# Splitting the layer-norm reciprocal-root chain across two pipeline steps and moving the centring operations in the Vector engine's schedule

A Trainium2 kernel in raw Bass, reviewed for correctness before it was run.

## The reference

~~~python
import numpy as np
import jax
import jax.numpy as jnp
def _softmax(x, axis=-1):
    return jax.nn.softmax(x, axis=axis)
def _gelu(x):
    return jax.nn.gelu(x, approximate=True)
def _silu(x):
    return jax.nn.silu(x)
def _sigmoid(x):
    return jax.nn.sigmoid(x)
def _layernorm(x, axis=-1, eps=1e-05):
    m = jnp.mean(x, axis=axis, keepdims=True)
    v = jnp.var(x, axis=axis, keepdims=True)
    return (x - m) / jnp.sqrt(v + eps)
def _scatter_add(tgt, idx, src, axis=0):
    return tgt.at[idx].add(src)
def _segment_sum(src, seg, n):
    return jax.ops.segment_sum(src, seg, n)
kernel_name = 'mk_xattn_seq_d1_seqx_r4_006ec0'
def setup_inputs(seed: int=0):
    np.random.seed(seed)
    _w = jnp.asarray
    def _rec_inputs():
        import jax
        import jax.numpy as jnp
        _rk = jax.random.key(seed)
        x = -0.0002928 + 1 * jax.random.normal(jax.random.fold_in(_rk, 1), (16, 256, 256), jnp.float32)
        _lenS = 256 - jax.random.randint(jax.random.fold_in(_rk, 7), (16,), 0, max(1, 256 // 4) + 1, jnp.int32)
        _lenS2 = 77 - jax.random.randint(jax.random.fold_in(_rk, 8), (16,), 0, max(1, 77 // 4) + 1, jnp.int32)
        _ctx_1024P = jax.random.normal(jax.random.fold_in(_rk, 11), (16, 16, 256), jnp.float32)
        _ctx_1024c = jax.random.dirichlet(jax.random.fold_in(_rk, 511), 0.3 * jnp.ones((16,), jnp.float32), (16, 77))
        _ctx_1024t = jnp.einsum('bsk,bkd->bsd', _ctx_1024c, _ctx_1024P)
        _ctx_1024t = _ctx_1024t * jax.lax.rsqrt(jnp.mean(jnp.square(_ctx_1024t)) + 1e-12) * 0.953939
        ctx_1024 = -1.39393e-06 + 0.999914 * (_ctx_1024t + 0.3 * jax.random.normal(jax.random.fold_in(_rk, 611), (16, 77, 256), jnp.float32))
        return (x, ctx_1024)
    x, ctx_1024 = _rec_inputs()
    def _L0_xattn_setup():
        import jax, jax.numpy as jnp
        import numpy as np
        D_MODEL = 256
        N_HEADS = 16
        D_K = D_MODEL // N_HEADS
        LN_EPS = 1e-05
        def _attention(query, key_value, W_qkv, b_qkv, W_o, b_o, ln_gamma, ln_beta):
            B, Sq, _ = query.shape
            Skv = key_value.shape[1]
            Wq, Wk, Wv = (W_qkv[:D_MODEL], W_qkv[D_MODEL:2 * D_MODEL], W_qkv[2 * D_MODEL:])
            bq, bk, bv = (b_qkv[:D_MODEL], b_qkv[D_MODEL:2 * D_MODEL], b_qkv[2 * D_MODEL:])
            Q = (query @ Wq.T + bq).reshape(B, Sq, N_HEADS, D_K).transpose(0, 2, 1, 3)
            K = (key_value @ Wk.T + bk).reshape(B, Skv, N_HEADS, D_K).transpose(0, 2, 1, 3)
            V = (key_value @ Wv.T + bv).reshape(B, Skv, N_HEADS, D_K).transpose(0, 2, 1, 3)
            scores = jnp.einsum('bhqd,bhkd->bhqk', Q.astype(jnp.float32), K.astype(jnp.float32))
            scores = scores / np.sqrt(D_K)
            attn = jax.nn.softmax(scores, axis=-1)
            context = jnp.einsum('bhqk,bhkd->bhqd', attn, V.astype(jnp.float32)).astype(query.dtype)
            context = context.transpose(0, 2, 1, 3).reshape(B, Sq, D_MODEL)
            output = context @ W_o.T + b_o
            x = output + query
            mu = jnp.mean(x, axis=-1, keepdims=True)
            var = jnp.mean(jnp.square(x - mu), axis=-1, keepdims=True)
            return (x - mu) / jnp.sqrt(var + LN_EPS) * ln_gamma + ln_beta
        key = jax.random.key(seed)
        ks = jax.random.split(key, 8)
        B, Sq, Skv = (2, 512, 512)
        scale = 1.0 / np.sqrt(D_MODEL)
        return {'query': jax.random.normal(ks[0], (B, Sq, D_MODEL), dtype=jnp.float32), 'key_value': jax.random.normal(ks[1], (B, Skv, D_MODEL), dtype=jnp.float32), 'W_qkv': jax.random.normal(ks[2], (3 * D_MODEL, D_MODEL), dtype=jnp.float32) * scale, 'b_qkv': jax.random.normal(ks[3], (3 * D_MODEL,), dtype=jnp.float32) * 0.01, 'W_o': jax.random.normal(ks[4], (D_MODEL, D_MODEL), dtype=jnp.float32) * scale, 'b_o': jax.random.normal(ks[5], (D_MODEL,), dtype=jnp.float32) * 0.01, 'ln_gamma': jnp.ones((D_MODEL,), dtype=jnp.float32), 'ln_beta': jnp.zeros((D_MODEL,), dtype=jnp.float32)}
    _L0_xattn_all = _L0_xattn_setup()
    _L0_xattn_in = {k: v for k, v in _L0_xattn_all.items() if k in ('W_qkv', 'b_qkv', 'W_o', 'b_o', 'ln_gamma', 'ln_beta')}
    del _L0_xattn_all
    return {'x': x, 'ctx_1024': ctx_1024, 'L0_xattn_W_qkv': _L0_xattn_in['W_qkv'], 'L0_xattn_b_qkv': _L0_xattn_in['b_qkv'], 'L0_xattn_W_o': _L0_xattn_in['W_o'], 'L0_xattn_b_o': _L0_xattn_in['b_o'], 'L0_xattn_ln_gamma': _L0_xattn_in['ln_gamma'], 'L0_xattn_ln_beta': _L0_xattn_in['ln_beta']}
def reference(x, ctx_1024, L0_xattn_W_qkv, L0_xattn_b_qkv, L0_xattn_W_o, L0_xattn_b_o, L0_xattn_ln_gamma, L0_xattn_ln_beta):
    import jax
    import jax.numpy as jnp
    def _L0_xattn_ref(query, key_value, W_qkv, b_qkv, W_o, b_o, ln_gamma, ln_beta):
        import jax, jax.numpy as jnp
        import numpy as np
        D_MODEL = 256
        N_HEADS = 16
        D_K = D_MODEL // N_HEADS
        LN_EPS = 1e-05
        def _attention(query, key_value, W_qkv, b_qkv, W_o, b_o, ln_gamma, ln_beta):
            B, Sq, _ = query.shape
            Skv = key_value.shape[1]
            Wq, Wk, Wv = (W_qkv[:D_MODEL], W_qkv[D_MODEL:2 * D_MODEL], W_qkv[2 * D_MODEL:])
            bq, bk, bv = (b_qkv[:D_MODEL], b_qkv[D_MODEL:2 * D_MODEL], b_qkv[2 * D_MODEL:])
            Q = (query @ Wq.T + bq).reshape(B, Sq, N_HEADS, D_K).transpose(0, 2, 1, 3)
            K = (key_value @ Wk.T + bk).reshape(B, Skv, N_HEADS, D_K).transpose(0, 2, 1, 3)
            V = (key_value @ Wv.T + bv).reshape(B, Skv, N_HEADS, D_K).transpose(0, 2, 1, 3)
            scores = jnp.einsum('bhqd,bhkd->bhqk', Q.astype(jnp.float32), K.astype(jnp.float32))
            scores = scores / np.sqrt(D_K)
            attn = jax.nn.softmax(scores, axis=-1)
            context = jnp.einsum('bhqk,bhkd->bhqd', attn, V.astype(jnp.float32)).astype(query.dtype)
            context = context.transpose(0, 2, 1, 3).reshape(B, Sq, D_MODEL)
            output = context @ W_o.T + b_o
            x = output + query
            mu = jnp.mean(x, axis=-1, keepdims=True)
            var = jnp.mean(jnp.square(x - mu), axis=-1, keepdims=True)
            return (x - mu) / jnp.sqrt(var + LN_EPS) * ln_gamma + ln_beta
        return _attention(query, key_value, W_qkv, b_qkv, W_o, b_o, ln_gamma, ln_beta)
    x = _L0_xattn_ref(x, ctx_1024, L0_xattn_W_qkv, L0_xattn_b_qkv, L0_xattn_W_o, L0_xattn_b_o, L0_xattn_ln_gamma, L0_xattn_ln_beta)
    return x
_drawn_inputs = setup_inputs
def setup_inputs(seed=0):
    import zlib
    import numpy as np
    out = dict(_drawn_inputs(seed))
    spreads = {'L0_xattn_ln_gamma': (1.0, 0.2), 'L0_xattn_ln_beta': (0.0, 0.1)}
    factors = {'L0_xattn_b_qkv': 6.543, 'L0_xattn_b_o': 6.257}
    for name, (base, spread) in spreads.items():
        noise = np.random.default_rng([zlib.crc32(name.encode()), seed]).standard_normal(out[name].shape)
        drawn = base * np.exp(spread * noise) if base else spread * noise
        out[name] = jnp.asarray(drawn.astype(out[name].dtype))
    for name, factor in factors.items():
        out[name] = (out[name] * factor).astype(out[name].dtype)
    return out
~~~

## The kernel before

This version passed the check below.

Parts that the change does not touch are left out, as marked.

~~~python
import math
from contextlib import ExitStack
import concourse.bass as bass
from concourse import mybir
F32 = mybir.dt.float32
F32R = mybir.dt.float32r
BF16 = mybir.dt.bfloat16
FP16 = mybir.dt.float16
I32 = mybir.dt.int32
U32 = mybir.dt.uint32
ALU = mybir.AluOpType
ACT = mybir.ActivationFunctionType
AX = mybir.AxisListType
B, SQ, D, SKV, H = 16, 256, 256, 77, 16
DK = D // H
P = 128
HALVES = 2
HH = H // HALVES
KC = D // P
QT = SQ // P
PAIR = 2 * SQ
PACKED = HH * SKV
TILES = -(-PACKED // P)
WIDE = TILES * P
UNITS = HALVES * TILES // 2
DMAX_HEADS = HH // 2
DMAX = QT * HALVES * 2
VW = DK + 1
VP = 3
GROUP = 4
GROUPS = B // GROUP
GK = GROUP * SKV
KSLOTS = 4
PSLOTS = 4
P32SLOTS = 2
MROWS = 32
LOW_TILES = 3
LN_EPS = 1e-5
SCALE = 1.0 / math.sqrt(DK)
EXP_SHIFT = 10 * math.log(2.0)
NEWTON = 3
LOOP_STEPS = 4
LOOPS = 2
LOOP_FIRST = 4
LAST_STEP = B + 2
CHAIN = 3 + 3 * NEWTON
def segments():
    out = []
    for t in range(TILES):
        for h in range(HH):
            a, b = max(P * t, SKV * h), min(P * (t + 1), SKV * (h + 1))
            if a < b:
                out.append((t, h, a - P * t, a - SKV * h, b - a, len(out)))
    return out
SEGMENTS = segments()
NSEG = len(SEGMENTS)
class Step:
    def __init__(self, first, i=None):
        self.first, self.i = first, i
        s = first
        self.scores = 0 <= s < B
        self.maxima = -1 <= s < B - 1
        self.output = 0 <= s - 1 < B
        self.norm = 0 <= s - 2 < B
        self.store = 0 <= s - 3 < B
        self.project_q = s % 2 == 0 and 0 <= s <= B - 4
        self.split_x = s % 2 == 0 and 0 <= s <= B - 6
        self.load_k = s % 2 == 0 and 2 <= s <= B - 4
    def lin(self, a, c, by=1):
        v = (a * self.first + c) // by
        return v if self.i is None else self.i * (a * LOOP_STEPS // by) + v
    def wait(self, eng, sem, a, c, by=1):
        if (a * self.first + c) // by > (0 if self.i is None else -1):
            eng.wait_ge(sem, self.lin(a, c, by))
    def batch(self, tensor, back, axis):
        if self.i is None:
            return tensor[self.first - back] if axis == 0 else tensor[:, self.first - back]
        at = bass.ds(self.lin(1, -back), 1)
        return (tensor[at].squeeze(0) if axis == 0 else tensor[:, at].squeeze(1))
def all_steps(eng, emit):
    for s in range(LOOP_FIRST):
        emit(Step(s))
    with eng.Fori(0, LOOPS) as i:
        for k in range(LOOP_STEPS):
            emit(Step(LOOP_FIRST + k, i))
    for s in range(LOOP_FIRST + LOOPS * LOOP_STEPS, LAST_STEP + 1):
        emit(Step(s))
def cross_attention_kernel(nc, xT, x, cT, wqT, wkT, wvT, woT, bias_cols, bias_rows, ident,
                           minus_low, minus_high, out):
    ctx = ExitStack()
    with ctx:
        def sb(name, shape, dt, stack=ctx):
            return stack.enter_context(nc.sbuf_tensor(name, shape, dt))
        def sem(name):
            return ctx.enter_context(nc.semaphore(name))
# ... lines 96 to 110 left out
        rows_sb = sb("rows_sb", [P, 3 * D], F32)
        bo_sb, gamma_sb, beta_sb = (rows_sb[:, D * n:D * (n + 1)] for n in range(3))
        maxima = sb("maxima", [P, QT, MROWS], F32)
        shift, warm = sb("shift", [P, 1], F32), sb("warm", [P, 1], F32)
        recip = sb("recip", [P, HALVES, QT, HH], F32)
        stats = sb("stats", [P, QT, 6], F32)
        meanvar = sb("meanvar", [P, QT, 2], F32)
        rs_v, rs_y, rs_t = sb("rs_v", [P, QT], F32), sb("rs_y", [P, 2, QT], F32), sb("rs_t", [P, QT], F32)
        early = ExitStack()
        w_raw = sb("w_raw", [P, 4, KC, D], F32, early)
# ... lines 121 to 131 left out
        x_rows = sb("x_rows", [P, 2, QT, D], F32)
        result = sb("result", [P, 2, QT, D], F32)
        def bank(name, shape):
            return ctx.enter_context(nc.psum_tensor(name, shape, F32))
        ps_s = [bank(f"ps_s{n}", [P, 2, SQ]) for n in range(2)]
        ps_acc = [bank(f"ps_acc{n}", [P, 512]) for n in range(2)]
        ps_d = [bank(f"ps_d{n}", [P, 512]) for n in range(2)]
        ps_x = [bank(f"ps_x{n}", [P, 512]) for n in range(2)]
        ld_w = [sem(f"ld_w{n}") for n in range(4)]
        ld_c = [sem(f"ld_c{n}") for n in range(2)]
        ld_cols, ld_rows, ld_ident, ld_minus = sem("ld_cols"), sem("ld_rows"), sem("ld_ident"), sem("ld_minus")
        ld_xT = sem("ld_xT")
        ld_k = [sem(f"ld_k{n}") for n in range(2)]
        ld_v = [sem(f"ld_v{n}") for n in range(2)]
        ld_x = [sem(f"ld_x{n}") for n in range(2)]
        st_out = [sem(f"st_out{n}") for n in range(2)]
        cleared_k, cleared_v, cleared_parts, cleared_m = [sem(f"cleared_k{n}") for n in range(2)], sem("cleared_v"), sem("cleared_parts"), sem("cleared_m")
        minus_set, shift_set = sem("minus_set"), sem("shift_set")
        w_hi, w_lo = sem("w_hi"), sem("w_lo")
        c_hi, c_lo = sem("c_hi"), sem("c_lo")
        bo_done = sem("bo_done")
        pe_bo, pe_k, pe_v = sem("pe_bo"), sem("pe_k"), sem("pe_v")
        k_hi, k_lo = sem("k_hi"), sem("k_lo")
        v_hi, v_rest1, v_mid, v_low = sem("v_hi"), sem("v_rest1"), sem("v_mid"), sem("v_low")
        x_hi, x_lo = sem("x_hi"), sem("x_lo")
        pe_q, q_hi, q_lo_done = sem("pe_q"), sem("q_hi"), sem("q_lo_done")
        pe_d, max_done, pe_m, m_done = sem("pe_d"), sem("max_done"), sem("pe_m"), sem("m_done")
        pe_s, exp16, rest16 = sem("pe_s"), sem("exp16"), sem("rest16")
        pe_e, rec_done, norm_done = sem("pe_e"), sem("rec_done"), sem("norm_done")
        pe_t, ctx_hi, ctx_lo = sem("pe_t"), sem("ctx_hi"), sem("ctx_lo")
        pe_o, x_biased, y_done = sem("pe_o"), sem("x_biased"), sem("y_done")
        stats_done, var_done, newton = sem("stats_done"), sem("var_done"), sem("newton")
        centred, scaled, result_done, finished = sem("centred"), sem("scaled"), sem("result_done"), sem("finished")
        block = ctx.enter_context(nc.Block())
        xT_v = xT.rearrange("(k p) q -> p k q", p=P)
        cT_v = cT.rearrange("(k p) q -> p k q", p=P)
        x_v = x.rearrange("(b t p) d -> b p t d", p=P, t=QT)
        out_v = out.rearrange("(b t p) d -> b p t d", p=P, t=QT)
        WK, WV, WQ, WO = range(4)
        split_w = {WK: (wk_h, wk_l), WV: (wv_h, wv_l), WQ: (wq_h, wq_l), WO: (wo_h, wo_l)}
        V_TASKS = B // 2
        def context_turned(s, f):
            return (ps_d[0], 0) if s == B and f else (ps_x[0], f * SQ)
        low_rows, high_rows = slice(P - MROWS, P), slice(0, MROWS)
        low_cols, high_cols = LOW_TILES * P, PACKED - LOW_TILES * P
        v_batch = HALVES * NSEG * VP * VW
        stage = vblk_all[:, (B - 2) * v_batch:].bitcast(F32)
        stage_low = stage[low_rows, 0:HALVES * low_cols].rearrange("p (f c) -> p f c", f=HALVES)
        stage_high = stage[high_rows, 0:HALVES * high_cols].rearrange("p (f c) -> p f c", f=HALVES)
        @block.sync
        def _(sp):
            def load_weight(n, w):
                sp.dma_start(w_raw[:, n], w.rearrange("(k p) n -> p k n", p=P)).then_inc(ld_w[n], 16)
            def load_k(batch, slot):
                for h in range(HH):
                    rows = slice(DK * h, DK * (h + 1))
                    sp.dma_start(
                        kblk[rows, 2 * slot:2 * slot + 2, :, :, SKV * h:SKV * (h + 1)].rearrange("p b f l k -> p (b f l) k").bitcast(F32),
                        kT[rows, bass.ds(batch, 2)].rearrange("p b f l k -> p (b f l) k").bitcast(F32)).then_inc(ld_k[slot], 16)
            def load_v(part):
                sp.wait_ge(cleared_v, (1, 3)[part])
                for done in (v_hi, v_mid, v_low):
                    sp.wait_ge(done, V_TASKS // 2 * (part + 1))
                b0, b1 = HALVES * B // 2 * part, HALVES * B // 2 * (part + 1)
                src = vparts[:].rearrange("p b (f h) v w -> p (b f) h (v w)", h=HH)
                dst = vblk.rearrange("p b f n v w -> p (b f) n (v w)")
                for t, h, row, key, n, seg in SEGMENTS:
                    sp.dma_start(dst[row:row + n, b0:b1, seg], src[key:key + n, b0:b1, h]).then_inc(ld_v[part], 16)
            load_weight(WK, wkT)
            sp.dma_start(c_raw[:, 0], cT_v[:, :, 0:GK]).then_inc(ld_c[0], 16)
            load_weight(WV, wvT)
            load_weight(WQ, wqT)
            sp.dma_start(xT_raw[:], xT_v[:, :, 0:PAIR]).then_inc(ld_xT, 16)
            sp.dma_start(stage_low, minus_low).then_inc(ld_minus, 16)
            sp.dma_start(stage_high, minus_high).then_inc(ld_minus, 16)
            sp.dma_start(ident_sb[:], ident).then_inc(ld_ident, 16)
            load_weight(WO, woT)
            sp.dma_start(rows_sb[:], bias_rows.partition_broadcast(P)).then_inc(ld_rows, 16)
            sp.wait_ge(cleared_k[0], 1)
            sp.wait_ge(cleared_k[1], 1)
            sp.wait_ge(k_lo, HALVES)
            load_k(0, 0)
            sp.wait_ge(x_lo, 1)
# ... lines 215 to 218 left out
            def step(S):
# ... lines 220 to 230 left out
                if S.scores:
# ... lines 232 to 235 left out
                    sp.dma_start(x_rows[:, s % 2], S.batch(x_v, 0, 0)).then_inc(ld_x[s % 2], 16)
                if S.store:
                    if s < LAST_STEP:
                        S.wait(sp, result_done, 1, -2)
                    else:
                        sp.wait_ge(finished, QT)
                    sp.dma_start(S.batch(out_v, 3, 0), result[:, (s - 3) % 2]).then_inc(st_out[(s - 3) % 2], 16)
            all_steps(sp, step)
# ... lines 244 to 246 left out
        def _(pe):
            def mm(o, w, m, start, stop):
                return nc.tensor.matmul(o, w, m, start=start, stop=stop, skip_group_check=True)
            def three(o, w, m):
                for k in range(KC):
                    ins = chunk(o, w, m, k, k == 0)
                return ins
            def chunk(o, w, m, k, start):
                for a, b in ((0, 0), (0, 1), (1, 0)):
                    ins = mm(o, w(a, k), m(b, k), start and (a, b) == (0, 0), k == KC - 1 and (a, b) == (1, 0))
                return ins
            def project_k(g):
                pe.wait_ge(c_lo, g + 1)
                for f in range(HALVES):
                    if g == 2:
                        pe.wait_ge(q_lo_done, f + 1)
                    elif g:
                        pe.wait_ge(k_lo, HALVES * (g - 1) + f + 1)
                    three(ps_x[f][:, 0:GK], lambda a, k: (wk_h, wk_l)[a][:, k, f * P:(f + 1) * P],
                          lambda b, k: (c_h, c_l)[b][:, g % 2, k, :]).then_inc(pe_k, 1)
            def project_v(g, n):
                if g:
                    pe.wait_ge(v_rest1, 2 * g + n - 1)
                for j in range(2):
                    at = (2 * n + j) * SKV
                    ins = three(ps_acc[n][0:SKV, j * D:(j + 1) * D],
                                lambda a, k: (c_h, c_l)[a][:, g % 2, k, at:at + SKV],
                                lambda b, k: (wv_h, wv_l)[b][:, k, :])
                ins.then_inc(pe_v, 1)
            def project_q(f):
                three(ps_x[f][:], lambda a, k: (wq_h, wq_l)[a][:, k, f * P:(f + 1) * P],
                      lambda b, k: (xT_h, xT_l)[b][:, k, :]).then_inc(pe_q, 1)
            pe.wait_ge(w_lo, 1)
            project_k(0)
# ... lines 281 to 290 left out
            def step(S, between={}):
                s = S.first
                nb = s + 1
                def max_bank(j):
                    return ps_d[((DMAX + 1) * nb + j) % 2]
                def max_scores(j):
                    t, f, n = j // 4, j // 2 % 2, j % 2
# ... lines 298 to 302 left out
                    elif j == 1:
                        S.wait(pe, m_done, 1, 1)
                    else:
                        S.wait(pe, max_done, DMAX, DMAX + j - 1)
                    q0 = nb % 2 * SQ + t * P
# ... lines 308 to 315 left out
                def score_tile(u, n):
# ... lines 317 to 327 left out
                    cols = slice(s % 2 * SQ, (s % 2 + 1) * SQ)
                    q = (q_low if t < LOW_TILES else q_high)[s // 2 % 2][:, f, cols]
                    o = ps_s[(UNITS * s + u) % 2][:, n, :]
                    mm(o, kblk[:, s % KSLOTS, f, 0, tile], q, True, False)
                    mm(o, kblk[:, s % KSLOTS, f, 0, tile], q_lo[s // 2 % 2][:, f, cols], False, False)
                    ins = mm(o, kblk[:, s % KSLOTS, f, 1, tile], q, False, True)
                    if n == 1:
                        ins.then_inc(pe_s, 1)
                def weigh(u, n, back):
                    g = 2 * u + n
                    f, t = divmod(g, TILES)
                    slot = (UNITS * (s - back) + u) % PSLOTS
                    heads = [x[1] for x in SEGMENTS if x[0] == t]
                    s0 = [x[5] for x in SEGMENTS if x[0] == t][0]
                    if n == 0:
                        S.wait(pe, rest16, UNITS, u + 1 - UNITS * back)
                    if t == 0:
                        S.wait(pe, norm_done, HALVES, f + 1 - HALVES * (back + 1))
                    if g == 0:
                        if s == LOOP_FIRST - 1:
# ... lines 348 to 351 left out
                    for qt in range(QT):
                        at = (qt * HH + heads[0]) * VW
                        o = ps_acc[f][:, at:at + len(heads) * VW].rearrange("p (n w) -> p n w", w=VW)
                        for j, (p, v) in enumerate(((p_h, 0), (p_h, 1), (p_h, 2), (p_l, 0), (p_l, 1))):
                            ins = mm(o, p[:, slot, n, qt * P:(qt + 1) * P],
                                     S.batch(vblk, back, 1)[:, f, s0:s0 + len(heads), v, :],
                                     t == 0 and qt == 0 and j == 0, t == TILES - 1 and qt == QT - 1 and j == 4)
                    if n == 1:
                        ins.then_inc(pe_e, 1)
                def turn_context(*halves):
                    S.wait(pe, norm_done, HALVES, halves[-1] - 1)
                    if S.project_q:
                        S.wait(pe, q_lo_done, 1, 3)
                    else:
                        S.wait(pe, ctx_lo, 1, -1)
                    for f in halves:
# ... lines 368 to 372 left out
                def project_out(*halves):
                    S.wait(pe, ctx_lo, 1, halves[-1] if s == B else 0)
                    if S.project_q:
                        S.wait(pe, q_lo_done, 1, 4)
                    else:
                        S.wait(pe, y_done, 1, -1)
                    if s == 1:
                        pe.wait_ge(w_lo, 4)
                    for qt in range(QT):
                        for k in halves:
                            ins = chunk(ps_x[1][:, qt * D:(qt + 1) * D],
                                        lambda a, k: (ctx_h, ctx_l)[a][:, k, qt * P:(qt + 1) * P],
                                        lambda b, k: (wo_h, wo_l)[b][:, k, :], k,
                                        k == 0 and (qt == 0 or len(halves) == HALVES))
                    if HALVES - 1 in halves:
                        ins.then_inc(pe_o, 1)
                def next_q(f):
                    if s == 0:
                        pe.wait_ge(k_lo, HALVES * (GROUPS - 1) + f + 1)
                    if f == 0:
                        S.wait(pe, x_lo, 1, 4, by=2)
                        S.wait(pe, ctx_lo, 1, -1)
                    else:
                        S.wait(pe, y_done, 1, -1)
                    project_q(f)
                tasks = {(0, 0): 0, (0, 1): 1, (1, 0): 2, (1, 1): 3, (2, 0): 4, (2, 1): 5, (3, 0): 6, (3, 1): 7,
                         (4, 1): DMAX}
                for u in range(UNITS):
                    for part in range(4):
                        if part < 2 and S.scores:
                            score_tile(u, part)
                        if part >= 2 and u < 2 and S.output:
                            weigh(u + 3, part - 2, 1)
                        if part >= 2 and u >= 2 and S.scores:
                            weigh(u - 2, part - 2, 0)
                        if (u, part) == (3, 1) and S.output and s < B:
                            turn_context(0, 1)
                        if (u, part) in tasks and S.maxima:
                            j = tasks[u, part]
                            max_scores(j) if j < DMAX else turn_maxima()
                    if u < 2 and S.project_q:
                        next_q(u)
                    if u == 4 and S.output and s < B:
                        project_out(0, 1)
                    if u in between:
# ... lines 418 to 430 left out
            project_v(1, 1)
            step(Step(-1), {0: project_bias, 1: lambda: project_k(2), 2: lambda: project_v(2, 0),
                            3: lambda: project_v(2, 1)})
            project_k(3)
            project_v(3, 0)
# ... lines 436 to 438 left out
        def _(act):
            copy, add = ACT.Copy, ACT.Identity
            weights = list(split_w.items())
            def load_context(g):
# ... lines 443 to 456 left out
            def key_hi(g):
                for f in range(HALVES):
                    act.wait_ge(pe_k, HALVES * g + f + 1)
                    nc.scalar.activation(kT[:, GROUP * g:GROUP * (g + 1), f, 0, :],
                                         ps_x[f][:, 0:GK].rearrange("p (b k) -> p b k", k=SKV), add,
                                         bias=bk_sb[:, f:f + 1]).then_inc(k_hi, 1)
            def value_part(v, part):
                return vparts[:, 2 * v:2 * v + 2, :, part, 0:DK].rearrange("p b h w -> p (b h) w")
            def value_hi(v):
                act.wait_ge(pe_v, v + 1)
# ... lines 467 to 472 left out
            def query_hi(f, slot):
                nc.scalar.activation(q_low[slot][:, f], ps_x[f][:], add, bias=bq_sb[:, f:f + 1])
                nc.scalar.activation(q_high[slot][:, f], ps_x[f][:], add, bias=bq_sb[:, f:f + 1]).then_inc(q_hi, 1)
            def split_x():
                nc.scalar.activation(xT_h[:], xT_raw[:], copy).then_inc(x_hi, 1)
# ... lines 478 to 497 left out
            def step(S):
# ... lines 499 to 509 left out
                def context_hi_part(*halves):
                    f, n = halves[0], len(halves)
                    S.wait(act, pe_t, 1, f if s == B else 0)
                    S.wait(act, pe_o, 1, -1)
                    bank, at = context_turned(s, f)
                    nc.scalar.activation(ctx_h[:, f:f + n], bank[:, at:at + n * SQ].rearrange("p (f q) -> p f q", q=SQ),
                                         copy).then_inc(ctx_hi, 1)
                def write_maxima():
# ... lines 518 to 522 left out
                    m = ps_d[((DMAX + 1) * nb + DMAX) % 2][0:MROWS, 0:SQ].unsqueeze(1).broadcast_to([MROWS, HALVES, SQ])
                    nc.scalar.activation(q_low[nb // 2 % 2][low_rows, :, cols], m, add, bias=shift[low_rows, 0:1])
                    nc.scalar.activation(q_high[nb // 2 % 2][high_rows, :, cols], m, add,
                                         bias=shift[high_rows, 0:1]).then_inc(m_done, 1)
                for u in range(UNITS):
# ... lines 528 to 533 left out
                    if u < HALVES and S.project_q:
                        S.wait(act, pe_q, 1, 3 + u)
                        S.wait(act, pe_s, UNITS, 0)
                        query_hi(u, (s // 2 + 1) % 2)
                    if u == 1 and S.store and s < LAST_STEP:
                        S.wait(act, newton, CHAIN, -2 * CHAIN)
                        S.wait(act, centred, QT, -2 * QT)
                        for t in range(QT):
                            r = result[:, (s - 3) % 2, t]
                            nc.scalar.activation(r, r, copy, scale=rs_y[:, (s - 3) % 2, t:t + 1]).then_inc(scaled, 1)
                    if s == B and u == 0:
                        context_hi_part(0)
                        context_hi_part(1)
                    if u == 3 and S.output and s < B:
                        context_hi_part(0, 1)
                    if u == 3 and S.split_x:
# ... lines 550 to 574 left out
        def _(dve):
            weights = list(split_w.items())
            v_ = nc.vector
            def lo(out_, whole, hi):
                return v_.tensor_tensor(out_, whole, hi.bitcast(F32), ALU.subtract)
            def lo_biased(out_, whole, bias, hi):
                return v_.scalar_tensor_tensor(out_, whole, bias, hi.bitcast(F32), ALU.add, ALU.subtract)
            v_.memset(shift[:], -EXP_SHIFT / SCALE).then_inc(shift_set, 1)
            v_.memset(kblk[:, 0].bitcast(F32), 0.0).then_inc(cleared_k[0], 1)
            v_.memset(maxima[:], 0.0).then_inc(cleared_m, 1)
            def weight_lo(n):
                w, (hi, low) = weights[n]
# ... lines 587 to 597 left out
            def value_part(v, part):
                return vparts[:, 2 * v:2 * v + 2, :, part, 0:DK].rearrange("p b h w -> p (b h) w")
            def value_rest(v):
                dve.wait_ge(v_hi, v + 1)
                if v >= 2:
                    dve.wait_ge(v_low, v - 1)
                v_.tensor_tensor(vrest[:, v % 2].rearrange("p b (h w) -> p (b h) w", w=DK),
                                 ps_acc[v % 2][0:SKV, :].rearrange("p (n w) -> p n w", w=DK),
                                 value_part(v, 0), ALU.subtract).then_inc(v_rest1, 1)
# ... lines 607 to 610 left out
            def set_minus():
                dve.wait_ge(cleared_k[0], 1)
                dve.wait_ge(cleared_k[1], 2)
                dve.wait_ge(ld_minus, 32)
                v_.tensor_copy(kblk[low_rows, :, :, 1, 0:low_cols],
                               stage_low.unsqueeze(1).broadcast_to([MROWS, KSLOTS, HALVES, low_cols])).then_inc(minus_set, 1)
                v_.tensor_copy(kblk[high_rows, :, :, 1, low_cols:PACKED],
                               stage_high.unsqueeze(1).broadcast_to([MROWS, KSLOTS, HALVES, high_cols])).then_inc(minus_set, 1)
            weight_lo(0)
# ... lines 620 to 635 left out
            def step(S, between={}):
                s = S.first
                def accumulated(f):
                    return ps_acc[f][:, 0:QT * HH * VW].rearrange("p (t h w) -> p t h w", t=QT, w=VW)
                def max_of(j):
                    t, f, n = j // 4, j // 2 % 2, j % 2
                    S.wait(dve, pe_d, DMAX, DMAX + j + 1)
                    if j == 0:
                        S.wait(dve, pe_m, 1, 1)
                    h0 = f * HH + n * DMAX_HEADS
                    v_.tensor_reduce(maxima[:, t, h0:h0 + DMAX_HEADS],
                                     ps_d[((DMAX + 1) * (s + 1) + j) % 2][:, 0:DMAX_HEADS * SKV]
                                     .rearrange("p (h k) -> p h k", k=SKV), AX.X, ALU.max).then_inc(max_done, 1)
                    if j in between:
                        between[j]()
                def denominators(f):
                    S.wait(dve, pe_e, UNITS, 0 if f else UNITS // 2 + 1 - UNITS)
                    v_.reciprocal(recip[:, f], accumulated(f)[:, :, :, DK]).then_inc(rec_done, 1)
                def normalize(f):
                    S.wait(dve, rec_done, HALVES, f + 1 - HALVES)
                    if f == 0:
                        S.wait(dve, pe_t, 1, -1)
                    v_.tensor_tensor(ctx_n[:, :, f * P:(f + 1) * P].rearrange("p t (h w) -> p t h w", w=DK),
                                     accumulated(f)[:, :, :, 0:DK],
                                     recip[:, f].unsqueeze(3).broadcast_to([P, QT, HH, DK]),
                                     ALU.mult).then_inc(norm_done, 1)
                def bias_x():
                    slot = (s - 1) % 2
                    S.wait(dve, ld_x[slot], 8, 8 - 8 * slot)
                    v_.tensor_tensor(x_rows[:, slot], x_rows[:, slot], bo_sb.unsqueeze(1).broadcast_to([P, QT, D]),
                                     ALU.add).then_inc(x_biased, 1)
                def residual():
                    S.wait(dve, pe_o, 1, -1)
                    S.wait(dve, x_biased, 1, -1)
                    S.wait(dve, centred, QT, -2 * QT)
                    v_.tensor_tensor(y[:].rearrange("p t d -> p (t d)"), ps_x[1][:],
                                     x_rows[:, s % 2].rearrange("p t d -> p (t d)"), ALU.add).then_inc(y_done, 1)
                    S.wait(dve, y_done, 1, -1)
                def statistics(t):
                    v_.bn_stats(stats[:, t], y[:, t]).then_inc(stats_done, 1)
                def aggregate():
                    for t in range(QT):
                        v_.bn_aggr(meanvar[:, t], stats[:, t]).then_inc(var_done, 1)
                root = rs_y[:, s % 2]
                guess = [
                    lambda: v_.tensor_scalar(rs_v[:], meanvar[:, :, 1], LN_EPS, None, ALU.add),
                    lambda: v_.tensor_scalar(rs_t[:].bitcast(I32), rs_v[:].bitcast(I32), 1, None,
                                             ALU.logical_shift_right),
                    lambda: v_.tensor_scalar(root.bitcast(I32), rs_t[:].bitcast(I32), -1.0, float(0x5F3759DF),
                                             ALU.mult, ALU.add)]
                newton_step = [
                    lambda: v_.scalar_tensor_tensor(rs_t[:], root, -0.5, root, ALU.mult, ALU.mult),
                    lambda: v_.tensor_tensor(rs_t[:], rs_t[:], rs_v[:], ALU.mult),
                    lambda: v_.scalar_tensor_tensor(root, rs_t[:], 1.5, root, ALU.add, ALU.mult)]
                chain = guess + NEWTON * newton_step
                def small(n):
                    if n == 0:
                        S.wait(dve, var_done, QT, -QT)
                    else:
                        S.wait(dve, newton, CHAIN, n - 2 * CHAIN)
                    if n == 2:
                        S.wait(dve, scaled, QT, -3 * QT)
                    chain[n]().then_inc(newton, 1)
                def centre(t):
                    o = s % 2
                    if t == 0:
                        S.wait(dve, st_out[o], 8, -16 - 8 * o)
                    v_.scalar_tensor_tensor(result[:, o, t], y[:, t], meanvar[:, t, 0:1], gamma_sb,
                                            ALU.subtract, ALU.mult).then_inc(centred, 1)
                def context_lo_part(*halves):
                    f, n = halves[0], len(halves)
                    S.wait(dve, ctx_hi, 1, f if s == B else 0)
                    S.wait(dve, pe_o, 1, -1)
                    bank, at = context_turned(s, f)
                    lo(ctx_l[:, f:f + n], bank[:, at:at + n * SQ].rearrange("p (f q) -> p f q", q=SQ),
                       ctx_h[:, f:f + n]).then_inc(ctx_lo, 1)
                def queries(f):
                    S.wait(dve, q_hi, 1, 3 + f)
                    query_lo(f, (s // 2 + 1) % 2)
                def when(on, *what):
                    if on:
                        for fn, *args in what:
                            fn(*args)
                when(S.output, (denominators, 0))
                when(S.maxima, (max_of, 0))
                when(S.output, (normalize, 0))
                when(S.maxima, (max_of, 1))
                when(S.norm, (residual,))
                when(s == B, (denominators, 1), (normalize, 1), (context_lo_part, 0))
                when(S.maxima, (max_of, 2))
                when(S.norm, (statistics, 0))
                when(S.project_q, (queries, 0))
                when(S.maxima, (max_of, 3))
                when(s == B, (context_lo_part, 1))
                when(S.norm, (statistics, 1))
                when(S.output and s < B, (denominators, 1))
                when(s == B - 1, (bias_x,))
                if S.norm:
                    S.wait(dve, stats_done, QT, -QT)
                when(S.maxima, (max_of, 4))
                when(S.norm, (aggregate,))
                when(S.output and s < B, (normalize, 1))
                when(S.norm, (small, 0))
                when(S.project_q, (queries, 1))
                when(S.norm, (small, 1))
                when(S.maxima, (max_of, 5))
                when(S.norm, (small, 2))
                when(S.maxima, (max_of, 6))
                when(S.norm, (small, 3))
                when(S.norm, (small, 4))
                when(S.maxima, (max_of, 7))
                when(S.norm, (small, 5))
                if S.split_x:
                    when(S.norm, (centre, 0), (small, 6), (centre, 1))
                    when(S.output and s < B, (context_lo_part, 0, 1))
                    when(S.norm, (small, 7))
                    S.wait(dve, x_hi, 1, 6, by=2)
                    split_x()
                    when(S.norm, *((small, n) for n in range(8, CHAIN)))
                else:
                    when(S.output and s < B, (context_lo_part, 0, 1))
                    when(S.norm, (small, 6), (centre, 0), (small, 7), (centre, 1))
                    when(S.norm, *((small, n) for n in range(8, CHAIN)))
                if s == LAST_STEP - 1:
                    dve.wait_ge(newton, CHAIN * B)
                    for t in range(QT):
                        r = result[:, (B - 1) % 2, t]
                        v_.scalar_tensor_tensor(r, r, root[:, t:t + 1], beta_sb, ALU.mult, ALU.add).then_inc(finished, 1)
            def values(g):
                value_rest(2 * g)
                value_rest(2 * g + 1)
            def output_bias():
                dve.wait_ge(ld_rows, 16)
                dve.wait_ge(pe_bo, 1)
                v_.tensor_tensor(bo_sb, ps_s[1][:, 0, :], bo_sb, ALU.add).then_inc(bo_done, 1)
            def split_second_x():
                dve.wait_ge(x_hi, 2)
                split_x()
            step(Step(-1), {1: lambda: context_lo(2), 3: lambda: (value_rest(3), context_lo(3)),
                            5: split_second_x, 7: lambda: key_lo(2)})
            values(2)
            weight_lo(3)
            output_bias()
            key_lo(3)
            values(3)
            all_steps(dve, step)
        @block.gpsimd
        def _(pool):
            g_ = nc.gpsimd
            g_.memset(kblk[:, 1].bitcast(F32), 0.0).then_inc(cleared_k[1], 1)
            g_.memset(kblk[:, 2:KSLOTS].bitcast(F32), 0.0).then_inc(cleared_k[1], 1)
            g_.memset(vparts[:, :, :, 0, DK:VW], 1.0).then_inc(cleared_parts, 1)
            g_.memset(vparts[:, :, :, 1:VP, DK:VW], 0.0).then_inc(cleared_parts, 1)
            words = vblk_all[:].bitcast(U32)
            staged = (B - 2) * v_batch // 2
            def value_low(v):
                pool.wait_ge(v_mid, v + 1)
                g_.tensor_tensor(vparts[:, 2 * v:2 * v + 2, :, 2, 0:DK].rearrange("p b h w -> p (b h) w"),
                                 vrest[:, v % 2].rearrange("p b (h w) -> p (b h) w", w=DK),
                                 vparts[:, 2 * v:2 * v + 2, :, 1, 0:DK].rearrange("p b h w -> p (b h) w"),
                                 ALU.subtract).then_inc(v_low, 1)
            half = B // 2 * v_batch // 2
            g_.memset(words[:, 0:half], 0).then_inc(cleared_v, 1)
            for v in range(3):
                value_low(v)
            g_.memset(words[:, half:staged], 0).then_inc(cleared_v, 1)
            value_low(3)
            pool.wait_ge(minus_set, 2)
            g_.memset(words[:, staged:], 0).then_inc(cleared_v, 1)
            for v in range(4, V_TASKS - 2):
                value_low(v)
            def step(S):
                s = S.first
                for u in range(UNITS):
# ... lines 810 to 816 left out
                    if s == 0 and u in (2, 3):
                        value_low(V_TASKS - 4 + u)
                    if u == (2 if s < B - 1 else 4) and S.store and s < LAST_STEP:
                        r = result[:, (s - 3) % 2]
                        S.wait(pool, scaled, QT, -2 * QT)
                        g_.tensor_tensor(r, r, beta_sb.unsqueeze(1).broadcast_to([P, QT, D]),
                                         ALU.add).then_inc(result_done, 1)
                    if u == 3 and S.output and s != B - 1:
                        slot = (s - 1) % 2
                        xr = x_rows[:, slot]
                        S.wait(pool, ld_x[slot], 8, 8 - 8 * slot)
                        if s == 1:
                            pool.wait_ge(bo_done, 1)
                        g_.tensor_tensor(xr, xr, bo_sb.unsqueeze(1).broadcast_to([P, QT, D]), ALU.add).then_inc(x_biased, 1)
            all_steps(pool, step)
def kernel(x, ctx_1024, L0_xattn_W_qkv, L0_xattn_b_qkv, L0_xattn_W_o, L0_xattn_b_o, L0_xattn_ln_gamma,
# ... lines 833 to 853 left out
    ins = [nc.dram_tensor(f"in_{k}", list(a.shape), F32, kind="ExternalInput").ap() for k, a in arrays.items()]
    out = nc.dram_tensor("out_dram", [B * SQ, D], F32, kind="ExternalOutput").ap()
    cross_attention_kernel(nc, *ins, out)
    r = run_bass_kernel_spmd(nc, [{f"in_{k}": a for k, a in arrays.items()}], core_ids=[0])
    return r.results[0]["out_dram"].reshape(B, SQ, D)
~~~

## The change

The twelve small dependent Vector operations that compute each batch's reciprocal standard deviation no longer all run in one step. In an ordinary step the first eight run, and the last four are spread through the start of the next step, between larger operations, so that their latency is hidden. The centring of the rows moves earlier to fill gaps in the chain. The final steps use their own split (six, then all twelve), so the tail drains sooner.

~~~diff
--- before.py
+++ after.py
@@ -43,8 +43,9 @@
 LOOPS = 2
 LOOP_FIRST = 4
 LAST_STEP = B + 2
 CHAIN = 3 + 3 * NEWTON
+KEPT = 8
 def segments():
     out = []
     for t in range(TILES):
         for h in range(HH):
@@ -169,8 +170,10 @@
         out_v = out.rearrange("(b t p) d -> b p t d", p=P, t=QT)
         WK, WV, WQ, WO = range(4)
         split_w = {WK: (wk_h, wk_l), WV: (wv_h, wv_l), WQ: (wq_h, wq_l), WO: (wo_h, wo_l)}
         V_TASKS = B // 2
+        def kept(s):
+            return CHAIN if s == LAST_STEP - 1 else 6 if s == B else KEPT
         def context_turned(s, f):
             return (ps_d[0], 0) if s == B and f else (ps_x[0], f * SQ)
         low_rows, high_rows = slice(P - MROWS, P), slice(0, MROWS)
         low_cols, high_cols = LOW_TILES * P, PACKED - LOW_TILES * P
@@ -675,28 +678,32 @@
                     v_.bn_stats(stats[:, t], y[:, t]).then_inc(stats_done, 1)
                 def aggregate():
                     for t in range(QT):
                         v_.bn_aggr(meanvar[:, t], stats[:, t]).then_inc(var_done, 1)
-                root = rs_y[:, s % 2]
-                guess = [
-                    lambda: v_.tensor_scalar(rs_v[:], meanvar[:, :, 1], LN_EPS, None, ALU.add),
-                    lambda: v_.tensor_scalar(rs_t[:].bitcast(I32), rs_v[:].bitcast(I32), 1, None,
-                                             ALU.logical_shift_right),
-                    lambda: v_.tensor_scalar(root.bitcast(I32), rs_t[:].bitcast(I32), -1.0, float(0x5F3759DF),
-                                             ALU.mult, ALU.add)]
-                newton_step = [
-                    lambda: v_.scalar_tensor_tensor(rs_t[:], root, -0.5, root, ALU.mult, ALU.mult),
-                    lambda: v_.tensor_tensor(rs_t[:], rs_t[:], rs_v[:], ALU.mult),
-                    lambda: v_.scalar_tensor_tensor(root, rs_t[:], 1.5, root, ALU.add, ALU.mult)]
-                chain = guess + NEWTON * newton_step
-                def small(n):
+                def chain(root):
+                    guess = [
+                        lambda: v_.tensor_scalar(rs_v[:], meanvar[:, :, 1], LN_EPS, None, ALU.add),
+                        lambda: v_.tensor_scalar(rs_t[:].bitcast(I32), rs_v[:].bitcast(I32), 1, None,
+                                                 ALU.logical_shift_right),
+                        lambda: v_.tensor_scalar(root.bitcast(I32), rs_t[:].bitcast(I32), -1.0, float(0x5F3759DF),
+                                                 ALU.mult, ALU.add)]
+                    newton_step = [
+                        lambda: v_.scalar_tensor_tensor(rs_t[:], root, -0.5, root, ALU.mult, ALU.mult),
+                        lambda: v_.tensor_tensor(rs_t[:], rs_t[:], rs_v[:], ALU.mult),
+                        lambda: v_.scalar_tensor_tensor(root, rs_t[:], 1.5, root, ALU.add, ALU.mult)]
+                    return guess + NEWTON * newton_step
+                def small(n, back=2):
                     if n == 0:
                         S.wait(dve, var_done, QT, -QT)
                     else:
-                        S.wait(dve, newton, CHAIN, n - 2 * CHAIN)
+                        S.wait(dve, newton, CHAIN, n - back * CHAIN)
                     if n == 2:
                         S.wait(dve, scaled, QT, -3 * QT)
-                    chain[n]().then_inc(newton, 1)
+                    chain(rs_y[:, (s - back) % 2])[n]().then_inc(newton, 1)
+                late = [n for n in range(kept(s - 1), CHAIN)] if S.store and s < LAST_STEP else []
+                def rest():
+                    if late:
+                        small(late.pop(0), 3)
                 def centre(t):
                     o = s % 2
                     if t == 0:
                         S.wait(dve, st_out[o], 8, -16 - 8 * o)
@@ -715,16 +722,22 @@
                 def when(on, *what):
                     if on:
                         for fn, *args in what:
                             fn(*args)
+                rest()
                 when(S.output, (denominators, 0))
+                rest()
                 when(S.maxima, (max_of, 0))
+                rest()
                 when(S.output, (normalize, 0))
+                rest()
                 when(S.maxima, (max_of, 1))
                 when(S.norm, (residual,))
+                rest()
                 when(s == B, (denominators, 1), (normalize, 1), (context_lo_part, 0))
                 when(S.maxima, (max_of, 2))
                 when(S.norm, (statistics, 0))
+                rest()
                 when(S.project_q, (queries, 0))
                 when(S.maxima, (max_of, 3))
                 when(s == B, (context_lo_part, 1))
                 when(S.norm, (statistics, 1))
@@ -734,34 +747,33 @@
                     S.wait(dve, stats_done, QT, -QT)
                 when(S.maxima, (max_of, 4))
                 when(S.norm, (aggregate,))
                 when(S.output and s < B, (normalize, 1))
+                when(s > B and S.norm, (centre, 0), (rest,), (centre, 1))
                 when(S.norm, (small, 0))
                 when(S.project_q, (queries, 1))
                 when(S.norm, (small, 1))
                 when(S.maxima, (max_of, 5))
                 when(S.norm, (small, 2))
                 when(S.maxima, (max_of, 6))
                 when(S.norm, (small, 3))
+                when(s <= B and S.norm, (centre, 0))
                 when(S.norm, (small, 4))
                 when(S.maxima, (max_of, 7))
                 when(S.norm, (small, 5))
+                when(s <= B and S.norm, (centre, 1))
+                when(S.output and s < B, (context_lo_part, 0, 1))
+                when(S.norm and kept(s) > 6, (small, 6))
                 if S.split_x:
-                    when(S.norm, (centre, 0), (small, 6), (centre, 1))
-                    when(S.output and s < B, (context_lo_part, 0, 1))
-                    when(S.norm, (small, 7))
                     S.wait(dve, x_hi, 1, 6, by=2)
                     split_x()
-                    when(S.norm, *((small, n) for n in range(8, CHAIN)))
-                else:
-                    when(S.output and s < B, (context_lo_part, 0, 1))
-                    when(S.norm, (small, 6), (centre, 0), (small, 7), (centre, 1))
-                    when(S.norm, *((small, n) for n in range(8, CHAIN)))
+                when(S.norm, *((small, n) for n in range(7, kept(s))))
                 if s == LAST_STEP - 1:
                     dve.wait_ge(newton, CHAIN * B)
                     for t in range(QT):
                         r = result[:, (B - 1) % 2, t]
-                        v_.scalar_tensor_tensor(r, r, root[:, t:t + 1], beta_sb, ALU.mult, ALU.add).then_inc(finished, 1)
+                        v_.scalar_tensor_tensor(r, r, rs_y[:, (B - 1) % 2, t:t + 1], beta_sb, ALU.mult,
+                                                ALU.add).then_inc(finished, 1)
             def values(g):
                 value_rest(2 * g)
                 value_rest(2 * g + 1)
             def output_bias():
~~~

## The check

The check is the build for the chip, then a run in the instruction-level simulator with its race detector on. The run must end, and the outputs must be finite and agree with the reference within bounds. The ways it can end:

A. it passes
B. a data race: two accesses to the same memory (SBUF, PSUM or DRAM) that nothing orders, a PSUM bank conflict among them
C. a semaphore race: a wait that different increments can meet, or an increment or clear that is not ordered with a wait and can change what the wait sees
D. deadlock or hang: instructions wait on each other for ever, whether the build finds the cycle, the simulator stops, or the run times out
E. NaN or inf turns up in an output or on the way
F. wrong values: finite, but they differ from the reference by more than the check allows
G. a read of memory that was never written or still holds another tile's data, or an access out of bounds
H. the build refuses the kernel: no space, an operand or instruction that the hardware rules do not allow, or a check of the builder such as low-precision accumulation
I. the chip stops the program with an error

## The review, before the run

**Chain counts.** `kept(s)` is 8 for s=2..15, 6 for s=16 and 12 for s=17.
- `late` at step s is `range(kept(s - 1), CHAIN)`: four items for s=3..16, six for s=17 and none at 18.
- Six `rest()` calls precede `aggregate`, so every late item is issued before `small(0)` of the same step.
- `newton` therefore still rises batch by batch, 12 each. The late wait is 12s+n−36 = 12(s−3)+n, which is right. In the loop it advances by 48 per trip. `newton >= CHAIN * B` = 192 is reached.

**rs_v, rs_t, rs_y.**
- `small(0)` overwrites `rs_v`. Its last reader, n=10, has been waited for by n=11.
- `small(1)` overwrites `rs_t` after a `newton` wait that covers the previous n=11.
- Root slots: `(s - back) % 2` gives batch b slot b%2 for both values of `back`. `small(2)` waits for `scaled` QT(s−3), which covers the slot's previous reader. The last use, `rs_y[:, (B - 1) % 2]`, is slot 1, as before.

**Scalar and GpSimd side.** The Scalar engine's u=1 scaling waits for `newton` 12(s−2), now reached after the fourth `rest()` of Vector step s.
- Ahead of that point, Vector waits only for `pe_e` 5(s−1)+3, for the PE's opening max-score tile, for `rec_done` and for `pe_t` s−1. None of these needs the Scalar engine's u=1 work.
- At s=16 the `context_hi_part` calls come at u=0, before the scaling. At s=17 the six late items need only `residual` and earlier work. No cycle found.

**Result slots.** `centre(0)` waits for `st_out` 8s−16−8(s%2). At s=17 that is 112, seven stores, the last issued at SP step 16. Moving this wait earlier in the step adds no dependence on the same step.

**y.** `residual` still waits for `centred` QT(s−2) before overwriting `y`.

**meanvar, s ≤ 16.** `centre(0)` and `centre(1)` follow `small(0)`, which executes `S.wait(dve, var_done, QT, -QT)`. Both `bn_aggr` writes are complete before `centre` reads `meanvar[:, t, 0:1]`. Safe.

**meanvar, s = 17. This is the place that deserves the least trust.** The new line is `when(s > B and S.norm, (centre, 0), (rest,), (centre, 1))`, and it stands before `when(S.norm, (small, 0))`.
- The emitted Vector order is: wait `stats_done`, `bn_aggr` 0, `bn_aggr` 1, wait `st_out[1]` ≥ 112, `centre(0)`, `centre(1)`, then the wait for `var_done` ≥ 32.
- `normalize(1)` is off at s=17. `late` is already empty, because six items met six earlier calls, so the middle `rest` emits neither an instruction nor a wait.
- The `st_out` wait concerns batch 13's store and says nothing about this step's aggregates.
- Both `centre` calls thus read the mean that `bn_aggr` has just written, with no completion wait between writer and reader. The only `var_done` wait comes too late.

The Trainium skill's VectorE page says the pipeline drain does not make a same-engine read-after-write safe, and that a per-partition statistic used as the next operation's scalar can be read stale. One intervening operation hid this on silicon in its measurement, but that is not a semaphore ordering. The kernel otherwise treats such pairs as needing a wait: `rec_done` before `normalize`, `stats_done` before `aggregate`, `y_done` before `statistics`, and `newton` between all chain operations. A detector that wants these waits will report `meanvar` at step 17.

**Final operation.** It reads `result` after `newton` reaches 192, from instructions issued after `centre`. This is covered as it was before.

**Numerics, shapes, space.** Formulas and tiles are unchanged. If the simulator executes in order, the values would be right, so the alternative outcome is a pass.

Chances: A 19%, B 73%, C 2%, D 3%, E 0.5%, F 1.5%, G 0.5%, H 0.3%, I 0.2%.

Forecast: B.

## The result

The version failed with a data race.

~~~text
RaceCondition: Single-core race (core 0)
READ(meanvar) without proper synchronization with prior op WRITE(meanvar) which is DVE instruction #553, but this READ is only synchronized with DVE instructions through #552.
Prior Instruction I-5494 : DVE BNStatsAggregate wait:S[stats_done]>=32 out=[dt.float32@meanvar_set:[[4, 128], [1, 2]]] in=[dt.float32@stats_set:[[12, 128], [1, 6]]]  update:S[var_done]++1
Current Instruction I-5497 : DVE TensorScalarPtr wait:S[st_out1]>=112 out=[dt.float32@result_set+512:[[1024, 128], [1, 256]]] in=[dt.float32@y_set:[[512, 128], [1, 256]], dt.float32@meanvar_set:[[4, 128], [1, 1]], dt.float32@rows_sb_set+256:[[768, 128], [1, 256]]] op0=AluOpType.subtract reverse0=False op1=AluOpType.mult reverse1=False apply_transpose=False is_tensor_scalar_addr=False is_scalar_tensor_tensor=True is_tensor_tensor_scan=False negate_second_output=False  update:S[centred]++1
~~~

## The repair

A later version passed the same check. Against the failing version:

~~~diff
--- before.py
+++ after.py
@@ -699,18 +699,19 @@
                     if n == 2:
                         S.wait(dve, scaled, QT, -3 * QT)
                     chain(rs_y[:, (s - back) % 2])[n]().then_inc(newton, 1)
                 late = [n for n in range(kept(s - 1), CHAIN)] if S.store and s < LAST_STEP else []
                 def rest():
                     if late:
                         small(late.pop(0), 3)
                 def centre(t):
                     o = s % 2
+                    S.wait(dve, var_done, QT, t + 1 - 2 * QT)
                     if t == 0:
                         S.wait(dve, st_out[o], 8, -16 - 8 * o)
                     v_.scalar_tensor_tensor(result[:, o, t], y[:, t], meanvar[:, t, 0:1], gamma_sb,
                                             ALU.subtract, ALU.mult).then_inc(centred, 1)
                 def context_lo_part(*halves):
                     f, n = halves[0], len(halves)
                     S.wait(dve, ctx_hi, 1, f if s == B else 0)
                     S.wait(dve, pe_o, 1, -1)
                     bank, at = context_turned(s, f)
@@ -730,31 +731,32 @@
                 rest()
                 when(S.output, (normalize, 0))
                 rest()
                 when(S.maxima, (max_of, 1))
                 when(S.norm, (residual,))
                 rest()
                 when(s == B, (denominators, 1), (normalize, 1), (context_lo_part, 0))
                 when(S.maxima, (max_of, 2))
                 when(S.norm, (statistics, 0))
-                rest()
                 when(S.project_q, (queries, 0))
                 when(S.maxima, (max_of, 3))
                 when(s == B, (context_lo_part, 1))
+                rest()
                 when(S.norm, (statistics, 1))
+                rest()
                 when(S.output and s < B, (denominators, 1))
                 when(s == B - 1, (bias_x,))
                 if S.norm:
                     S.wait(dve, stats_done, QT, -QT)
                 when(S.maxima, (max_of, 4))
                 when(S.norm, (aggregate,))
                 when(S.output and s < B, (normalize, 1))
-                when(s > B and S.norm, (centre, 0), (rest,), (centre, 1))
+                when(s > B and S.norm, (rest,), (centre, 0), (rest,), (centre, 1), (rest,))
                 when(S.norm, (small, 0))
                 when(S.project_q, (queries, 1))
                 when(S.norm, (small, 1))
                 when(S.maxima, (max_of, 5))
                 when(S.norm, (small, 2))
                 when(S.maxima, (max_of, 6))
                 when(S.norm, (small, 3))
                 when(s <= B and S.norm, (centre, 0))
                 when(S.norm, (small, 4))
~~~

## Which parts matter

Each of these was run through the same check:

- only the part of the repair at lines 708 to 708 (from `if t == 0:`) of the failing version: passed the check
- only the part of the repair at lines 739 to 739 (from `rest()`) of the failing version: failed with a data race, as before
- only the part of the repair at lines 743 to 744 (from `when(S.norm, (statistics, 1))`) of the failing version: failed with a data race, as before
- only the part of the repair at lines 751 to 751 (from `when(s > B and S.norm, (centre, 0), (rest,), (centre, 1))`) of the failing version: failed with a data race, as before

## Why

**The fault.** Two pieces of code make it together. The new line `when(s > B and S.norm, (centre, 0), (rest,), (centre, 1))` stands ahead of `when(S.norm, (small, 0))`. At that revision `centre` has only one wait of its own, `S.wait(dve, st_out[o], 8, -16 - 8 * o)`. The wait for the aggregates, `S.wait(dve, var_done, QT, -QT)`, sits inside `small` under `n == 0`.

B is 16, so among the steps with `S.norm` the line acts only at s = 17. There the order on the Vector engine is:

- `statistics(1)`.
- The wait for `stats_done` of 2·17 − 2 = 32, then `bn_aggr` for t = 0 and for t = 1.
- No `normalize(1)`, since `S.output` is false at s = 17.
- The wait for `st_out[1]` of 8·17 − 16 − 8 = 112, then `centre(0)`.
- A `rest` that emits nothing, since `kept(16)` is 6 and the six earlier `rest()` calls emptied `late`.
- `centre(1)`, and only then `small(0)` with its wait for `var_done` of 32.

The message matches this. The writer carries `S[stats_done]>=32`. The reader carries `S[st_out1]>=112`, writes `result_set+512` (slot 1, t = 0) and reads `meanvar_set:[[4, 128], [1, 1]]`, so it is `centre(0)`.

The `stats_done` wait reaches `statistics(1)`, the Vector instruction just ahead of the first aggregate. That fits "only synchronized with DVE instructions through #552" with the write at #553. Batch 13's store says nothing about this aggregate.

At s ≤ 16 both `centre` calls follow `small(0)`, whose `var_done` wait of 2s − 2 covers both aggregates. The earlier version had that order at every step.

**The repair.** The line that cures the fault is `S.wait(dve, var_done, QT, t + 1 - 2 * QT)` in `centre`. Steps 2 to 16 give 30 increments, and at s = 17 the two aggregates bring 31 and 32. The wait asks for 31 at t = 0 and 32 at t = 1, so each `centre` waits for the completion of the aggregate it reads. This is a real ordering, not a silenced check. At s ≤ 16 it repeats what `small(0)` already waited for.

Run alone, this part passed. Each of the other three parts, run alone, failed with the same race. They only remove or add `rest()` calls:

- Removing line 739 leaves one late item for the middle `rest`, between the two `centre` calls. `centre(0)` is still uncovered.
- The part at lines 743 to 744 alone, or line 751 alone, emits the same instructions as the failing version, because `late` is already empty.
- In the full repair too, the sixth late item at s = 17 lands between `statistics(0)` and `statistics(1)`, as it did before. By this count those hunks, taken together, change no instruction.

**Not settled.** The tool stopped at `centre(0)`. By the same order `centre(1)` has no wait for its aggregate either, but no run reports it. Moving both calls behind `small(0)` at s = 17 should also work (not run).

## On a chip

The ordering is truly missing: the Trainium skill's VectorE page says the pipeline drain does not make a same-engine read-after-write safe, and measured a per-partition statistic read stale as the next operation's scalar operand. That page also reports that one intervening Vector operation removed the effect. Here each reader has one (the second `bn_aggr` before `centre(0)`, and `centre(0)` before `centre(1)`), so harm on a chip is possible but not shown.

## The review in hindsight

The review named the cause, the step and the letter. What decided it was writing out the Vector order for s = 17 alone, with the disabled calls removed. That showed that `normalize(1)` is off, that the middle `rest` emits nothing, and that `small(0)` with the only `var_done` wait comes after both `centre` calls.

It also worked out the wait standing in front of the reader, "`st_out[1]` ≥ 112", and saw that this concerns batch 13's store. The tool printed the same number.

It closed the case s ≤ 16 with its own line of code instead of treating all steps alike, and so put the fault in the one step where the order differs. No flaw bears on the forecast; the list of what Vector waits for ahead of the fourth `rest()` leaves out `pe_m` (in `max_of(0)`) and `newton`. Its remark that one intervening operation hid the effect could have been applied to this order, where the second `bn_aggr` already stands between writer and reader. That bears on the chip, not on the forecast.

## What to carry to other kernels

When an operation is moved ahead of another on the same engine, look for waits that it inherited from the one it passed. Here `centre` relied on the `var_done` wait inside `small(0)` and lost it in a single step.

Write out the order for each special step of the pipeline, with the calls that are off there removed. Put a wait in the function that does the read, so that it moves with the read.

In-order issue on the Vector engine does not replace that wait, either for the race detector or by the skill's measurements.
